# Stage one: attention-times-value matmuls on the tensor engine issued for two heads at a time, with their waits, counts and call sites

A Trainium2 kernel in raw Bass, reviewed for correctness before it was run.

## The reference

~~~python
import numpy as np
import jax
import jax.numpy as jnp
def _softmax(x, axis=-1):
    return jax.nn.softmax(x, axis=axis)
def _gelu(x):
    return jax.nn.gelu(x, approximate=True)
def _silu(x):
    return jax.nn.silu(x)
def _sigmoid(x):
    return jax.nn.sigmoid(x)
def _layernorm(x, axis=-1, eps=1e-05):
    m = jnp.mean(x, axis=axis, keepdims=True)
    v = jnp.var(x, axis=axis, keepdims=True)
    return (x - m) / jnp.sqrt(v + eps)
def _scatter_add(tgt, idx, src, axis=0):
    return tgt.at[idx].add(src)
def _segment_sum(src, seg, n):
    return jax.ops.segment_sum(src, seg, n)
kernel_name = 'mk_seq_preln_d2_jaxref_r4_4008fd'
def setup_inputs(seed: int=0):
    np.random.seed(seed)
    _w = jnp.asarray
    def _L0_attn_setup():
        import jax, jax.numpy as jnp
        import numpy as np
        D_MODEL = 256
        NUM_HEADS = 16
        HEAD_DIM = D_MODEL // NUM_HEADS
        CURVATURE = 1.0
        def _hyperbolic_distance(q, k, c):
            q_norm_sq = jnp.sum(q * q, axis=-1, keepdims=True)
            k_norm_sq = jnp.sum(k * k, axis=-1)[..., None, :]
            qk = jnp.einsum('bhnd,bhmd->bhnm', q, k)
            diff_sq = q_norm_sq + k_norm_sq - 2.0 * qk
            denom = (1.0 - c * q_norm_sq) * (1.0 - c * k_norm_sq)
            denom = jnp.maximum(denom, 1e-06)
            cosh_arg = 1.0 + 2.0 * c * diff_sq / denom
            cosh_arg = jnp.maximum(cosh_arg, 1.0)
            return jnp.arccosh(cosh_arg)
        key = jax.random.key(seed)
        kx, kq, kk, kv, ko = jax.random.split(key, 5)
        B, N = (2, 512)
        s = 1.0 / np.sqrt(D_MODEL)
        return {'x': jax.random.normal(kx, (B, N, D_MODEL), dtype=jnp.float32), 'wq': jax.random.normal(kq, (D_MODEL, D_MODEL), dtype=jnp.float32) * s, 'wk': jax.random.normal(kk, (D_MODEL, D_MODEL), dtype=jnp.float32) * s, 'wv': jax.random.normal(kv, (D_MODEL, D_MODEL), dtype=jnp.float32) * s, 'wo': jax.random.normal(ko, (D_MODEL, D_MODEL), dtype=jnp.float32) * s}
    _L0_attn_in = _L0_attn_setup()
    def _L0_ffn_setup():
        import jax, jax.numpy as jnp
        import numpy as np
        B, S, D = (1, 512, 256)
        E, K, F = (64, 8, 192)
        SF = 192
        C = 128
        ROUTED_SCALE = 1.0
        def _moe_forward(x, router_w, w_gate, w_up, w_down, ws_gate_up, ws_down):
            T = x.shape[0]
            logits = x.astype(jnp.float32) @ router_w.T
            probs = jax.nn.softmax(logits, axis=-1)
            topk_w, topk_ids = jax.lax.top_k(probs, K)
            topk_w = topk_w / jnp.sum(topk_w, axis=-1, keepdims=True)
            topk_w = topk_w.astype(x.dtype)
            N = T * K
            flat_e = topk_ids.reshape(-1)
            flat_w = topk_w.reshape(-1)
            tok = jnp.arange(N) // K
            onehot = flat_e[:, None] == jnp.arange(E)[None, :]
            pos = jnp.cumsum(onehot, axis=0)[jnp.arange(N), flat_e] - 1
            valid = pos < C
            idx = jnp.where(valid, flat_e * C + pos, E * C)
            x_buf = jnp.zeros((E * C + 1, x.shape[1]), x.dtype).at[idx].set(x[tok])
            xb = x_buf[:E * C].reshape(E, C, -1)
            g = jnp.einsum('ecd,edf->ecf', xb, w_gate)
            u = jnp.einsum('ecd,edf->ecf', xb, w_up)
            h = jax.nn.silu(g) * u
            y = jnp.einsum('ecf,efd->ecd', h, w_down).reshape(E * C, -1)
            safe = jnp.where(valid, idx, 0)
            contrib = y[safe] * (flat_w * valid.astype(flat_w.dtype))[:, None]
            routed = jax.ops.segment_sum(contrib, tok, num_segments=T)
            routed = routed * ROUTED_SCALE
            gu = x @ ws_gate_up
            sg, su = (gu[:, :SF], gu[:, SF:])
            shared = jax.nn.silu(sg) * su @ ws_down
            return routed + shared
        key = jax.random.key(seed)
        ks = jax.random.split(key, 7)
        w = 0.02
        return {'hidden_states': jax.random.normal(ks[0], (B, S, D), jnp.float32), 'router_w': jax.random.normal(ks[1], (E, D), jnp.float32) * w, 'w_gate': jax.random.normal(ks[2], (E, D, F), jnp.float32) * w, 'w_up': jax.random.normal(ks[3], (E, D, F), jnp.float32) * w, 'w_down': jax.random.normal(ks[4], (E, F, D), jnp.float32) * w, 'ws_gate_up': jax.random.normal(ks[5], (D, 2 * SF), jnp.float32) * w, 'ws_down': jax.random.normal(ks[6], (SF, D), jnp.float32) * w}
    _L0_ffn_in = _L0_ffn_setup()
    def _L1_attn_setup():
        import jax, jax.numpy as jnp
        import numpy as np
        B, T = (4, 512)
        D_MODEL = 256
        N_HEADS = 8
        HEAD_DIM = 64
        KV_LRANK = 64
        def _orthogonalize_per_head(w):
            chunks = w.reshape(N_HEADS, HEAD_DIM, D_MODEL)
            def ns(m):
                A = m @ m.T
                Bm = 1.5 * jnp.eye(HEAD_DIM, dtype=m.dtype) - 0.5 * A
                return Bm @ m
            return jax.vmap(ns)(chunks).reshape(w.shape)
        key = jax.random.key(seed)
        ks = jax.random.split(key, 6)
        def lin(k, out_dim, in_dim):
            bound = 1.0 / np.sqrt(in_dim)
            return jax.random.uniform(k, (out_dim, in_dim), jnp.float32, -bound, bound)
        Wq = _orthogonalize_per_head(lin(ks[0], N_HEADS * HEAD_DIM, D_MODEL))
        return {'x': jax.random.normal(ks[1], (B, T, D_MODEL), jnp.float32), 'Wq': Wq, 'Wkv_down': lin(ks[2], KV_LRANK, D_MODEL), 'Wk_up': lin(ks[3], N_HEADS * HEAD_DIM, KV_LRANK), 'Wv_up': lin(ks[4], N_HEADS * HEAD_DIM, KV_LRANK), 'Wo': lin(ks[5], D_MODEL, N_HEADS * HEAD_DIM)}
    _L1_attn_in = _L1_attn_setup()
    def _L1_ffn_setup():
        import jax, jax.numpy as jnp
        import numpy as np
        B, T, D = (4, 512, 256)
        H, DH, E, SEL = (8, 64, 5, 2)
        def _topk_mask(logits, k):
            _, idx = jax.lax.top_k(logits, k)
            return jnp.sum(jax.nn.one_hot(idx, logits.shape[-1], dtype=logits.dtype), axis=-2)
        key = jax.random.key(seed)
        ks = jax.random.split(key, 7)
        s = 0.02
        x = jax.random.normal(ks[0], (B, T, D), dtype=jnp.float32)
        Wq = jax.random.normal(ks[1], (D, H * DH), dtype=jnp.float32) * s
        Wk = jax.random.normal(ks[2], (D, H * DH), dtype=jnp.float32) * s
        Ws = jax.random.normal(ks[3], (D, H * E), dtype=jnp.float32) * s
        Wd = jax.random.normal(ks[4], (D, H * E), dtype=jnp.float32) * s
        Wv = jax.random.normal(ks[5], (E, D, DH), dtype=jnp.float32) * s
        Wo = jax.random.normal(ks[6], (E, DH, D), dtype=jnp.float32) * s
        return {'x': x, 'Wq': Wq, 'Wk': Wk, 'Ws': Ws, 'Wd': Wd, 'Wv': Wv, 'Wo': Wo}
    _L1_ffn_in = _L1_ffn_setup()
    _d = {'L0_attn_x': _L0_attn_in['x'], 'L0_attn_wq': _L0_attn_in['wq'], 'L0_attn_wk': _L0_attn_in['wk'], 'L0_attn_wv': _L0_attn_in['wv'], 'L0_attn_wo': _L0_attn_in['wo'], 'L0_ffn_router_w': _L0_ffn_in['router_w'], 'L0_ffn_w_gate': _L0_ffn_in['w_gate'], 'L0_ffn_w_up': _L0_ffn_in['w_up'], 'L0_ffn_w_down': _L0_ffn_in['w_down'], 'L0_ffn_ws_gate_up': _L0_ffn_in['ws_gate_up'], 'L0_ffn_ws_down': _L0_ffn_in['ws_down'], 'L1_attn_Wq': _L1_attn_in['Wq'], 'L1_attn_Wkv_down': _L1_attn_in['Wkv_down'], 'L1_attn_Wk_up': _L1_attn_in['Wk_up'], 'L1_attn_Wv_up': _L1_attn_in['Wv_up'], 'L1_attn_Wo': _L1_attn_in['Wo'], 'L1_ffn_Wq': _L1_ffn_in['Wq'], 'L1_ffn_Wk': _L1_ffn_in['Wk'], 'L1_ffn_Ws': _L1_ffn_in['Ws'], 'L1_ffn_Wd': _L1_ffn_in['Wd'], 'L1_ffn_Wv': _L1_ffn_in['Wv'], 'L1_ffn_Wo': _L1_ffn_in['Wo']}
    _x0 = _d['L0_attn_x']
    _d['L0_attn_x'] = jax.random.normal(jax.random.fold_in(jax.random.key(seed), 1), (8, 512, 256), dtype=_x0.dtype)
    del _x0
    return _d
def reference(L0_attn_x, L0_attn_wq, L0_attn_wk, L0_attn_wv, L0_attn_wo, L0_ffn_router_w, L0_ffn_w_gate, L0_ffn_w_up, L0_ffn_w_down, L0_ffn_ws_gate_up, L0_ffn_ws_down, L1_attn_Wq, L1_attn_Wkv_down, L1_attn_Wk_up, L1_attn_Wv_up, L1_attn_Wo, L1_ffn_Wq, L1_ffn_Wk, L1_ffn_Ws, L1_ffn_Wd, L1_ffn_Wv, L1_ffn_Wo):
    def _L0_attn_ref(x, wq, wk, wv, wo):
        import jax, jax.numpy as jnp
        import numpy as np
        D_MODEL = 256
        NUM_HEADS = 16
        HEAD_DIM = D_MODEL // NUM_HEADS
        CURVATURE = 1.0
        def _hyperbolic_distance(q, k, c):
            q_norm_sq = jnp.sum(q * q, axis=-1, keepdims=True)
            k_norm_sq = jnp.sum(k * k, axis=-1)[..., None, :]
            qk = jnp.einsum('bhnd,bhmd->bhnm', q, k)
            diff_sq = q_norm_sq + k_norm_sq - 2.0 * qk
            denom = (1.0 - c * q_norm_sq) * (1.0 - c * k_norm_sq)
            denom = jnp.maximum(denom, 1e-06)
            cosh_arg = 1.0 + 2.0 * c * diff_sq / denom
            cosh_arg = jnp.maximum(cosh_arg, 1.0)
            return jnp.arccosh(cosh_arg)
        B, N, D = x.shape
        H, Dh = (NUM_HEADS, HEAD_DIM)
        q = (x @ wq.T).reshape(B, N, H, Dh).transpose(0, 2, 1, 3)
        k = (x @ wk.T).reshape(B, N, H, Dh).transpose(0, 2, 1, 3)
        v = (x @ wv.T).reshape(B, N, H, Dh).transpose(0, 2, 1, 3)
        dist = _hyperbolic_distance(q, k, CURVATURE)
        attn = jax.nn.softmax(-dist, axis=-1)
        out = jnp.einsum('bhnm,bhmd->bhnd', attn, v)
        out = out.transpose(0, 2, 1, 3).reshape(B, N, D)
        return out @ wo.T
    def _L0_ffn_ref(hidden_states, router_w, w_gate, w_up, w_down, ws_gate_up, ws_down):
        import jax, jax.numpy as jnp
        import numpy as np
        B, S, D = (1, 512, 256)
        E, K, F = (64, 8, 192)
        SF = 192
        C = 128
        ROUTED_SCALE = 1.0
        def _moe_forward(x, router_w, w_gate, w_up, w_down, ws_gate_up, ws_down):
            T = x.shape[0]
            logits = x.astype(jnp.float32) @ router_w.T
            probs = jax.nn.softmax(logits, axis=-1)
            topk_w, topk_ids = jax.lax.top_k(probs, K)
            topk_w = topk_w / jnp.sum(topk_w, axis=-1, keepdims=True)
            topk_w = topk_w.astype(x.dtype)
            N = T * K
            flat_e = topk_ids.reshape(-1)
            flat_w = topk_w.reshape(-1)
            tok = jnp.arange(N) // K
            onehot = flat_e[:, None] == jnp.arange(E)[None, :]
            pos = jnp.cumsum(onehot, axis=0)[jnp.arange(N), flat_e] - 1
            valid = pos < C
            idx = jnp.where(valid, flat_e * C + pos, E * C)
            x_buf = jnp.zeros((E * C + 1, x.shape[1]), x.dtype).at[idx].set(x[tok])
            xb = x_buf[:E * C].reshape(E, C, -1)
            g = jnp.einsum('ecd,edf->ecf', xb, w_gate)
            u = jnp.einsum('ecd,edf->ecf', xb, w_up)
            h = jax.nn.silu(g) * u
            y = jnp.einsum('ecf,efd->ecd', h, w_down).reshape(E * C, -1)
            safe = jnp.where(valid, idx, 0)
            contrib = y[safe] * (flat_w * valid.astype(flat_w.dtype))[:, None]
            routed = jax.ops.segment_sum(contrib, tok, num_segments=T)
            routed = routed * ROUTED_SCALE
            gu = x @ ws_gate_up
            sg, su = (gu[:, :SF], gu[:, SF:])
            shared = jax.nn.silu(sg) * su @ ws_down
            return routed + shared
        b, s, d = hidden_states.shape
        x = hidden_states.reshape(-1, d)
        out = _moe_forward(x, router_w, w_gate, w_up, w_down, ws_gate_up, ws_down)
        return out.reshape(b, s, d)
    def _L1_attn_ref(x, Wq, Wkv_down, Wk_up, Wv_up, Wo):
        import jax, jax.numpy as jnp
        import numpy as np
        B, T = (4, 512)
        D_MODEL = 256
        N_HEADS = 8
        HEAD_DIM = 64
        KV_LRANK = 64
        def _orthogonalize_per_head(w):
            chunks = w.reshape(N_HEADS, HEAD_DIM, D_MODEL)
            def ns(m):
                A = m @ m.T
                Bm = 1.5 * jnp.eye(HEAD_DIM, dtype=m.dtype) - 0.5 * A
                return Bm @ m
            return jax.vmap(ns)(chunks).reshape(w.shape)
        b, t, _ = x.shape
        q = (x @ Wq.T).reshape(b, t, N_HEADS, HEAD_DIM)
        kv_latent = x @ Wkv_down.T
        k = (kv_latent @ Wk_up.T).reshape(b, t, N_HEADS, HEAD_DIM)
        v = (kv_latent @ Wv_up.T).reshape(b, t, N_HEADS, HEAD_DIM)
        scale = HEAD_DIM ** (-0.5)
        scores = jnp.einsum('bqhd,bkhd->bhqk', q, k) * scale
        attn = jax.nn.softmax(scores, axis=-1)
        out = jnp.einsum('bhqk,bkhd->bqhd', attn, v)
        out = out.reshape(b, t, N_HEADS * HEAD_DIM)
        return out @ Wo.T
    def _L1_ffn_ref(x, Wq, Wk, Ws, Wd, Wv, Wo):
        import jax, jax.numpy as jnp
        import numpy as np
        B, T, D = (4, 512, 256)
        H, DH, E, SEL = (8, 64, 5, 2)
        def _topk_mask(logits, k):
            _, idx = jax.lax.top_k(logits, k)
            return jnp.sum(jax.nn.one_hot(idx, logits.shape[-1], dtype=logits.dtype), axis=-2)
        e, d, dh = Wv.shape
        h = Wq.shape[1] // dh
        b, t, _ = x.shape
        scale = dh ** (-0.5)
        q = (x @ Wq).reshape(b, t, h, dh).transpose(0, 2, 1, 3)
        k = (x @ Wk).reshape(b, t, h, dh).transpose(0, 2, 1, 3)
        gl_v = (x @ Ws).reshape(b, t, h, e)
        wv = _topk_mask(gl_v, SEL) * jax.nn.sigmoid(gl_v)
        xv = jnp.einsum('btd,edk->btek', x, Wv)
        v = jnp.einsum('bthe,btek->bhtk', wv, xv)
        scores = jnp.einsum('bhid,bhjd->bhij', q * scale, k)
        probs = jax.nn.softmax(scores, axis=-1)
        attn = jnp.einsum('bhij,bhjd->bihd', probs, v)
        gl_o = (x @ Wd).reshape(b, t, h, e)
        mask_o = _topk_mask(gl_o, SEL)
        out = jnp.einsum('bthe,bthk,ekd->btd', mask_o, attn, Wo)
        return out
    x = L0_attn_x
    x = x + _L0_attn_ref(_layernorm(x, axis=-1), L0_attn_wq, L0_attn_wk, L0_attn_wv, L0_attn_wo)
    x = x + _L0_ffn_ref(_layernorm(x, axis=-1), L0_ffn_router_w, L0_ffn_w_gate, L0_ffn_w_up, L0_ffn_w_down, L0_ffn_ws_gate_up, L0_ffn_ws_down)
    x = x + _L1_attn_ref(_layernorm(x, axis=-1), L1_attn_Wq, L1_attn_Wkv_down, L1_attn_Wk_up, L1_attn_Wv_up, L1_attn_Wo)
    x = x + _L1_ffn_ref(_layernorm(x, axis=-1), L1_ffn_Wq, L1_ffn_Wk, L1_ffn_Ws, L1_ffn_Wd, L1_ffn_Wv, L1_ffn_Wo)
    return x
_drawn_inputs = setup_inputs
def setup_inputs(seed=0):
    import zlib
    import numpy as np
    out = dict(_drawn_inputs(seed))
    spreads = {}
    factors = {'L0_attn_wq': 7.966,
     'L0_attn_wk': 6.954,
     'L0_ffn_router_w': 8.0,
     'L0_ffn_w_gate': 8.0,
     'L0_ffn_w_up': 8.0,
     'L0_ffn_w_down': 8.0,
     'L0_ffn_ws_gate_up': 3.845,
     'L0_ffn_ws_down': 3.858,
     'L1_attn_Wq': 7.898,
     'L1_attn_Wkv_down': 4.427,
     'L1_attn_Wk_up': 7.813,
     'L1_attn_Wv_up': 4.21,
     'L1_attn_Wo': 4.145,
     'L1_ffn_Wq': 8.0,
     'L1_ffn_Wk': 8.0,
     'L1_ffn_Ws': 6.127,
     'L1_ffn_Wd': 6.743,
     'L1_ffn_Wv': 3.709,
     'L1_ffn_Wo': 3.695}
    for name, (base, spread) in spreads.items():
        noise = np.random.default_rng([zlib.crc32(name.encode()), seed]).standard_normal(out[name].shape)
        drawn = base * np.exp(spread * noise) if base else spread * noise
        out[name] = jnp.asarray(drawn.astype(out[name].dtype))
    for name, factor in factors.items():
        out[name] = (out[name] * factor).astype(out[name].dtype)
    return out
~~~

## The kernel before

This version passed the check below.

Parts that the change does not touch are left out, as marked.

~~~python
from contextlib import ExitStack
import numpy as np
import concourse.bass as bass
from concourse import mybir
F32 = mybir.dt.float32
F32R = mybir.dt.float32r
BF16 = mybir.dt.bfloat16
I32 = mybir.dt.int32
U32 = mybir.dt.uint32
ALU = mybir.AluOpType
ACT = mybir.ActivationFunctionType
AX = mybir.AxisListType.X
P = 128
B, N, D = 8, 512, 256
T = B * N
NT = N // P
DC = D // P
EPS = 1e-5
H0, DH0 = 16, 16
GH = 4
NG = H0 // GH
QV = DH0 + 2
SL = 64
RING = 2 * GH
CLAMP = 1e-6
SURE = 1e-3
E, K, F, CAP = 64, 8, 192, 128
FC = F - P
ROW = D + E
SLOTS = E * CAP
LOW = -3.0e38
H1, DH1, R1 = 8, 64, 64
C1 = H1 * DH1 // P
SE, SEL = 5, 2
SV = SE * DH1
# ... lines 36 to 47 left out
class View:
# ... lines 49 to 57 left out
    def next(self, name, n=1):
        return self.tally(name).add(n)
    def due(self, name, lag, n=1):
        self.value = self.tally(name).add(n, back=lag)
        return not (isinstance(self.value, int) and self.value <= 0)
    def all_due(self, name):
        return self.due(name, 0, 0)
    def enter(self, turn):
        self.turn = turn
# ... lines 67 to 72 left out
WORK_A = DC + 2 * NT + 2 + 4 * NT
WORK_C = NG + DC + NT + DC + 1 + 1 + NT + DC + NT
PER_BATCH = dict(
    x_in=16, res_in=16, var=1, rstd=1, xn=1, signs=1, clamps=1, work=WORK_A + WORK_C,
    work_free=WORK_A + WORK_C, split=NT, scores=2 * H0, scores_free=2 * H0, u=H0, root=H0, w=H0,
    p=H0, pv=H0, o_sb=NG, ao=1, x1=1, var2=1, rstd2=1, xn2=1, mask=1, shifted=1, exps=1,
    weights=1, slots=1, ids_free=1, scattered=16 * NT * K, gu=1, silu=1, hid=1, acc=1,
    xn2_out=16, weights_out=16, acc_out=16,
)
def stage_one(nc, sems, sb, ps, dram, cst, TIDF):
    x_b, xn_b, pw_b, acc_b, table = dram
    TURNS = (B - 2) // 2
# ... lines 85 to 88 left out
    XL = sb("XL", [P, NT, D])
    XN = sb("XN", [P, NT, D])
    XT = sb("XT", [P, DC, N])
    QK = sb("QK", [P, NT, 2 * H0, QV])
    SQ = sb("SQ", [P, NT, 2 * H0 * DH0])
    ST = sb("ST", [P, 2 * H0, SL])
    QT = sb("QT", [P, H0 // 2, N], F32R)
    KT = sb("KT", [P, H0 // 2, N], F32R)
    V = [sb(f"VAL{i}", [P, NT, H0, DH0 + 1]) for i in range(2)]
    TT = sb("TT", [P, RING, NT, N])
    SS = sb("SS", [P, 2, NT, N])
    OS = sb("OS", [P, N])
    AO = sb("AO", [P, NT, D])
    X1 = sb("X1", [P, NT, D])
    XN2 = sb("XN2", [P, NT, D])
    GU = sb("GU", [P, NT, 2 * F])
    LG = sb("LG", [P, NT, E])
    MM = sb("MM", [P, NT, E])
    MK = sb("MK", [P, NT, E])
    MKB = sb("MKB", [P, NT, E], BF16)
    LS = sb("LS", [P, NT, E])
    PW = sb("PW", [P, NT, E])
    V1 = sb("V1", [P, NT, E])
    V2 = sb("V2", [P, NT, E])
    CNT = sb("CNT", [P, E])
    M8 = sb("M8", [P, NT, K])
    K8 = sb("K8", [P, NT, K])
    KO = sb("KO", [P, NT * K])
    IDX = sb("IDX", [P, NT * K], U32)
    TID = sb("TID", [P, NT], U32)
    NR = sb("NR", [P, NT, 2 * H0])
    AM = [sb(f"AM{i}", [P, NT, 2 * H0]) for i in range(2)]
    RR = sb("RR", [P, NT, 2 * H0])
    MX = sb("MX", [P, 2])
    MS = sb("MS", [2, 2])
    SLOW = sb("SLOW", [P, 2])
    SLOWI = [sb(f"SLOWI{i}", [P, 1], I32) for i in range(2)]
    RI = sb("RI", [P, NT, GH])
# ... lines 127 to 131 left out
    SC = [ps(f"SC{i}", [P, 2, N]) for i in range(2)]
    OB = ps("OB", [P, N])
    NQ = ps("NQ", [P, N])
    WK = [ps(f"WK{i}", [P, N]) for i in range(2)]
    def pipeline(eng, first, step, last):
        v = View(sems, per, TURNS)
        v.items = 0
        first(v)
        for g in range(NG):
            step(v, 0, 0, g, False, True)
        with eng.Fori(0, TURNS) as turn:
            v.enter(turn)
            for half in range(2):
                for g in range(NG):
                    step(v, 2 * turn + 1 + half, (1 + half) % 2, g, True, True)
        v.leave()
        for g in range(NG):
            step(v, B - 1, (B - 1) % 2, g, True, False)
        last(v)
    CARRY = {2: ["norm2", "turn2", "logits", "gate_up"], 3: ["turn", "project01", "project23", "norms"]}
    REST = {2: ["gate_up_rest", "slots", "norm"], 3: ["clamps"]}
    OF_BEFORE = ("norm2", "turn2", "logits", "gate_up", "gate_up_rest", "slots")
    def carry(v, parts, names, par, before, after):
        for name in names:
            if name in parts and (before if name in OF_BEFORE else after):
                parts[name](v, 1 - par)
    def bank_of(v):
# ... lines 159 to 161 left out
    with block as block:
        @block.sync
        def _(sp):
# ... lines 165 to 179 left out
            def step(v, b, par, g, before, after):
                if g == 0 and after:
                    sp.wait_ge(sems["xn"], v.next("xn"))
                    sp.dma_start(XL[:], x_b[b + 1]).then_inc(sems["x_in"], 16)
                if g == 0 and before:
                    residual(v, b - 1)
                if g == 2 and before:
                    store_xn(v, b - 1)
                if g == 3 and before:
                    store_rest(v, b - 1)
            def last(v):
# ... lines 191 to 197 left out
        def _(pe):
            def work(v):
                if v.due("work_free", 2):
                    pe.wait_ge(sems["work_free"], v.value)
                return bank_of(v)
# ... lines 203 to 212 left out
                    ins = pe.matmul(bank[:, c0:c0 + n], XT[:, c, j * P:(j + 1) * P], w[:, c, :],
                                    start=(c == 0), stop=(c == DC - 1))
                return ins
            def turn(v, par):
                pe.wait_ge(sems["xn"], v.next("xn"))
                for c in range(DC):
                    transposes(v, XN, c * P)
            def project(j0):
                def run(v, par):
                    operands_in(v)
                    for j in range(j0, j0 + 2):
                        product(work(v), j, wqkv[:, :, 0:2 * D], 2 * D).then_inc(sems["work"], 1)
                        product(work(v), j, wqkv[:, :, 2 * D:3 * D], D).then_inc(sems["work"], 1)
                return run
            def clamps(v, par):
                pe.wait_ge(sems["signs"], v.next("signs"))
                bank = work(v)
                pe.transpose(bank[0:2, 0:P], MX[:], ident[:]).then_inc(sems["work"], 1)
                pe.wait_ge(sems["clamps"], v.next("clamps"))
                bank = work(v)
                pe.matmul(bank[:, 0:2], onesf[0:2, :], MS[:], start=True, stop=True).then_inc(sems["work"], 1)
            def turn_halves(v):
                for j in range(NT):
                    pe.wait_ge(sems["split"], v.next("split"))
                    for side in range(2):
                        for half in range(2):
                            bank = work(v)
                            for r in range(4):
                                h = H0 * side + 2 * (4 * half + r)
                                ins = pe.transpose(bank[:, r * P:(r + 1) * P],
                                                   ST[:, h:h + 2, :].rearrange("p a b -> p (a b)"), ident[:])
                            ins.then_inc(sems["work"], 1)
            def scores(v, h):
                r, pair = SL * (h % 2), h // 2
                for half in range(2):
                    if v.due("scores_free", 2):
                        pe.wait_ge(sems["scores_free"], v.value)
                    for m in range(2):
                        mt = 2 * half + m
                        ins = pe.matmul(SC[half][:, m, :], KT[r:r + 3 * QV, pair, mt * P:(mt + 1) * P],
                                        QT[r:r + 3 * QV, pair, :], start=True, stop=True)
                    if half == 0:
                        ins.then_inc(sems["scores"], 1)
                pe.matmul(NQ[:], selq[r:r + 3 * QV, :], QT[r:r + 3 * QV, pair, :],
                          start=True, stop=True).then_inc(sems["scores"], 1)
            def attend(v, par, h):
                r = 32 * (h % GH)
                if h % GH == 0 and v.due("o_sb", 1):
                    pe.wait_ge(sems["o_sb"], v.value)
                pe.wait_ge(sems["p"], v.next("p"))
                for mt in range(NT):
                    ins = pe.matmul(OB[r:r + DH0 + 1, :], V[par][:, mt, h, :], TT[:, h % RING, mt, :],
                                    start=(mt == 0), stop=(mt == NT - 1))
                ins.then_inc(sems["pv"], 1)
            def turn_group(v):
                if v.all_due("o_sb"):
                    pe.wait_ge(sems["o_sb"], v.value)
                bank = work(v)
                for j in range(NT):
                    ins = pe.transpose(bank[:, j * P:(j + 1) * P], OS[:, j * P:(j + 1) * P], ident[:])
                ins.then_inc(sems["work"], 1)
            def output(v):
                pe.wait_ge(sems["ao"], v.next("ao"))
                for c in range(DC):
                    transposes(v, AO, c * P)
                operands_in(v)
                for j in range(NT):
                    product(work(v), j, wo, D).then_inc(sems["work"], 1)
            def turn2(v, par):
                pe.wait_ge(sems["xn2"], v.next("xn2"))
                for c in range(DC):
                    transposes(v, XN2, c * P)
            def logits(v, par):
                operands_in(v)
                bank = work(v)
                for j in range(NT):
                    ins = product(bank, j, wrt, E, j * E)
                ins.then_inc(sems["work"], 1)
            def gate_up(j0):
                def run(v, par):
                    for j in range(j0, j0 + 2):
                        product(work(v), j, wgu, 2 * F).then_inc(sems["work"], 1)
                return run
            def slots(v, par):
                pe.wait_ge(sems["mask"], v.next("mask"))
                bank = work(v)
                for j in range(NT + 1):
                    for i in range(min(j + 1, NT)):
                        ins = pe.matmul(bank[:, j * E:(j + 1) * E], strict[:] if i == j else ones16[:],
                                        MKB[:, i, :], start=(i == 0), stop=(i == min(j, NT - 1)))
                ins.then_inc(sems["work"], 1)
            def shared(v):
                pe.wait_ge(sems["hid"], v.next("hid"))
                transposes(v, GU, 0)
                transposes(v, GU, F - P)
                operands_in(v)
                for j in range(NT):
                    bank = work(v)
                    pe.matmul(bank[:, 0:D], XT[:, 0, j * P:(j + 1) * P], wdn[:, 0, :], start=True, stop=False)
                    pe.matmul(bank[:, 0:D], XT[P - FC:P, 1, j * P:(j + 1) * P], wdn[P - FC:P, 1, :],
                              start=False, stop=True).then_inc(sems["work"], 1)
            parts = dict(turn=turn, project01=project(0), project23=project(2), clamps=clamps, turn2=turn2,
                         logits=logits, gate_up=gate_up(0), gate_up_rest=gate_up(2), slots=slots)
            def first(v):
                carry(v, parts, CARRY[3] + REST[3], 1, False, True)
                turn_halves(v)
            def step(v, b, par, g, before, after):
                if g == 0:
                    operands_in(v)
                for i in range(GH):
                    scores(v, GH * g + i)
                    if g >= 2:
                        attend(v, par, GH * (g - 2) + i)
                    elif before:
                        attend(v, 1 - par, GH * (NG + g - 2) + i)
                    if g >= 2:
                        carry(v, parts, [CARRY[g][i]], par, before, after)
                if g >= 2 or before:
                    turn_group(v)
                if g == 1 and before:
                    output(v)
                if g >= 2:
                    carry(v, parts, REST[g], par, before, after)
                if g == 3:
                    if before:
                        shared(v)
                    if after:
                        turn_halves(v)
            def last(v):
                for g in (NG - 2, NG - 1):
                    for i in range(GH):
                        attend(v, (B - 1) % 2, GH * g + i)
                    turn_group(v)
                output(v)
                carry(v, parts, CARRY[2] + REST[2], 0, True, False)
                shared(v)
            pipeline(pe, first, step, last)
        @block.vector
        def _(dve):
            slow = [None, None]
            def stats(v, x, i, name):
                for j in range(NT):
                    dve.bn_stats(stat[i][:, j, :], x[:, j, :])
                dve.drain()
                for j in range(NT):
                    dve.bn_aggr(mv[i][:, j, :], stat[i][:, j, :])
                dve.drain()
                dve.tensor_scalar(var[i][:], mv[i][:, :, 1], EPS, None, ALU.add).then_inc(sems[name], 1)
            def normalise(v, out, x, i, name, ready):
                dve.wait_ge(sems[name], v.next(name))
                for j in range(NT):
                    ins = dve.tensor_scalar(out[:, j, :], x[:, j, :], mv[i][:, j, 0:1], rstd[i][:, j:j + 1],
                                            ALU.subtract, ALU.mult)
                ins.then_inc(sems[ready], 1)
            def evacuate(v, dst, view):
                dve.wait_ge(sems["work"], v.next("work"))
                bank = bank_of(v)
                dve.tensor_copy(dst, view(bank)).then_inc(sems["work_free"], 1)
            def heads(lo, hi):
                return lambda bank: bank[:, lo:hi].rearrange("p (h d) -> p h d", d=DH0)
            def norm(v, par):
                normalise(v, XN, XL, 0, "rstd", "xn")
            def turn(v, par):
                for c in range(DC):
                    evacuate(v, XT[:, c, :], lambda bank: bank[:])
            def project(j0):
                def run(v, par):
                    for j in range(j0, j0 + 2):
                        evacuate(v, QK[:, j, :, 0:DH0], heads(0, 2 * D))
                        evacuate(v, V[par][:, j, :, 0:DH0], heads(0, D))
                return run
            def norms(v, par):
                dve.drain()
                qk = QK[:, :, :, 0:DH0].rearrange("p j h d -> p (j h) d")
                sq = SQ[:].rearrange("p j (h d) -> p (j h) d", d=DH0)
                dve.tensor_tensor(sq, qk, qk, ALU.mult)
                dve.drain()
# ... lines 390 to 399 left out
            def clamps(v, par):
                am = AM[par]
                qk = QK[:, :, :, 0:DH0].rearrange("p j h d -> p (j h) d")
                dve.wait_ge(sems["work"], v.next("work"))
                bank = bank_of(v)
# ... lines 405 to 422 left out
                dve.drain()
                dve.tensor_tensor(QK[:, :, q, DH0], NR[:, :, q], RR[:, :, q], ALU.mult)
                dve.tensor_copy(QK[:, :, q, DH0 + 1], RR[:, :, q])
                dve.tensor_scalar(QK[:, :, k, DH0], RR[:, :, k], -0.5, None, ALU.mult)
                dve.scalar_tensor_tensor(QK[:, :, k, DH0 + 1], NR[:, :, k], -0.5, RR[:, :, k], ALU.mult, ALU.mult)
                dve.tensor_tensor(qk, qk, RR[:].rearrange("p j h -> p (j h)").unsqueeze(2).to_broadcast([P, NT * 2 * H0, DH0]),
                                  ALU.mult)
                dve.drain()
# ... lines 431 to 445 left out
            def distances(v, par, h, is_slow):
                tt = TT[:, h % RING]
                if v.due("pv", RING):
                    dve.wait_ge(sems["pv"], v.value)
                if is_slow:
                    aq, den = SQ[:, 0, :], SQ[:, 1, :]
# ... lines 452 to 456 left out
                if is_slow:
                    dve.tensor_scalar(aq, NQ[:], -1.0, 1.0, ALU.mult, ALU.add)
                    dve.drain()
                    for mt in range(NT):
                        dve.tensor_scalar(den, aq, AM[par][:, mt, H0 + h:H0 + h + 1], CLAMP, ALU.mult, ALU.max)
                        dve.drain()
                        dve.reciprocal(den, den)
                        dve.drain()
                        ins = dve.scalar_tensor_tensor(tt[:, mt, :], SC[mt // 2][:, mt % 2, :], 0.0, den,
                                                       ALU.max, ALU.mult)
                        dve.drain()
                        if mt % 2:
                            ins.then_inc(sems["scores_free"], 1)
            def square(v, h):
                if v.due("w", 2):
                    dve.wait_ge(sems["w"], v.value)
                tt, ss = TT[:, h % RING], SS[:, h % 2]
                dve.scalar_tensor_tensor(ss, tt, 2.0, tt, ALU.add, ALU.mult).then_inc(sems["u"], 1)
            def scores(v, par, h):
# ... lines 476 to 485 left out
            def collect(v, g):
                dve.tensor_copy(OS[:], OB[:]).then_inc(sems["o_sb"], 1)
                dve.wait_ge(sems["work"], v.next("work"))
                bank = bank_of(v)
                view = bank[:].rearrange("p (j r d) -> p j r d", j=NT, r=GH)
                dve.reciprocal(RI[:], view[:, :, :, DH0])
                dve.drain()
                out = AO[:].rearrange("p j (h d) -> p j h d", d=DH0)[:, :, GH * g:GH * g + GH, :]
                for j in range(NT):
                    ins = dve.tensor_tensor(out[:, j], view[:, j, :, 0:DH0],
                                            RI[:, j, :].unsqueeze(2).to_broadcast([P, GH, DH0]), ALU.mult)
                ins.then_inc(sems["work_free"], 1)
                if g == NG - 1:
                    dve.drain()
                    dve.sem_inc(sems["ao"], 1)
# ... lines 501 to 593 left out
            def first(v):
                dve.memset(CNT[:], 0.0)
                dve.memset(ST[:], 0.0)
                dve.memset(OB[:], 0.0)
                for i in range(2):
                    dve.memset(V[i][:], 1.0)
# ... lines 600 to 605 left out
            def step(v, b, par, g, before, after):
                for i in range(GH):
                    scores(v, par, GH * g + i)
                    if i < 2:
                        square(v, GH * g + i)
                    if g >= 2:
                        carry(v, parts, [CARRY[g][i]], par, before, after)
                if g >= 2 or before:
                    collect(v, (g - 2) % NG)
                for i in range(2, GH):
                    square(v, GH * g + i)
                if g == 1:
                    if before:
# ... lines 619 to 629 left out
            def last(v):
                dve.wait_ge(sems["pv"], B * H0 - GH)
                collect(v, NG - 2)
                dve.wait_ge(sems["pv"], B * H0)
                collect(v, NG - 1)
                output(v)
                carry(v, parts, CARRY[2] + REST[2], 0, True, False)
# ... lines 637 to 639 left out
        def _(act):
            def roots(v, g):
                for h in range(GH * g, GH * g + GH):
                    act.wait_ge(sems["u"], v.next("u"))
                    act.activation(SS[:, h % 2], SS[:, h % 2], ACT.Sqrt).then_inc(sems["root"], 1)
            def numerators(v, g):
                for h in range(GH * g, GH * g + GH):
                    act.wait_ge(sems["w"], v.next("w"))
                    act.activation(TT[:, h % RING], TT[:, h % RING], ACT.Ln, bias=1.0)
                    act.drain()
                    act.activation(TT[:, h % RING], TT[:, h % RING], ACT.Exp, scale=-1.0).then_inc(sems["p"], 1)
            def route(v):
                act.wait_ge(sems["shifted"], v.next("shifted"))
# ... lines 653 to 655 left out
            def step(v, b, par, g, before, after):
                if g >= 2 or before:
                    act.preload_act_table_set("natural_log_exp_and_others")
                    numerators(v, (g - 2) % NG)
                if g == 3 and before:
                    route(v)
                roots(v, g)
            def last(v):
                act.preload_act_table_set("natural_log_exp_and_others")
                numerators(v, NG - 2)
                numerators(v, NG - 1)
                route(v)
            pipeline(act, lambda v: None, step, last)
        @block.gpsimd
        def _(pool):
# ... lines 671 to 689 left out
            def step(v, b, par, g, before, after):
                for i in range(GH):
                    h = GH * g + i
                    pool.wait_ge(sems["root"], v.next("root"))
                    tt = TT[:, h % RING].rearrange("p a b -> p (a b)")
                    ss = SS[:, h % 2].rearrange("p a b -> p (a b)")
                    pool.tensor_tensor(tt, tt, ss, ALU.add).then_inc(sems["w"], 1)
                    if g == 3 and before:
                        if i == 0:
                            pool.wait_ge(sems["slots"], v.next("slots"))
                            pool.sem_inc(sems["slots_seen"], 1)
                        scatter_tile(v, i)
                if g == 1 and before:
                    rsqrt(v, 1, "var2", "rstd2")
                if g == 1 and after:
                    rsqrt(v, 0, "var", "rstd")
                if g == 3 and before:
                    scattered(v)
            def last(v):
# ... lines 709 to 712 left out
UN = 4
PER_EXPERT = dict(
    added=16, x_tr=1, xe=1, gu_e=1, sg=1, h_e=1, h_tr=1, he=1, y=1, ys=1, idx=1,
)
def stage_two(nc, sems, sb, ps, dram, ident):
    row_d, acc_d, slot_d, w_gu, w_dn = dram
    TURNS = E // UN - 2
# ... lines 720 to 722 left out
    WG = [sb(f"WG{i}", [P, DC, 2 * F]) for i in range(UN)]
    WD = [sb(f"WD{i}", [P, 2, D]) for i in range(UN)]
    XG = [sb(f"XG{i}", [P, ROW]) for i in range(UN)]
    IG = [sb(f"IG{i}", [P, 1], U32) for i in range(UN)]
    IA = [sb(f"IA{i}", [P, 1], U32) for i in range(UN)]
    XE = [sb(f"XE{i}", [P, DC, P]) for i in range(2)]
    SG = [sb(f"SG{i}", [P, F]) for i in range(2)]
    HS = [sb(f"HS{i}", [P, F]) for i in range(2)]
    HE = [sb(f"HE{i}", [P, 2, P]) for i in range(2)]
    YS = [sb(f"YS{i}", [P, D]) for i in range(2)]
    SI = sb("SI", [E, CAP], U32)
    SF = sb("SF", [E, CAP])
    IDS = sb("IDS", [P, E], U32)
# ... lines 736 to 752 left out
    with nc.Block() as block:
        @block.sync
        def _(sp):
            def step(v, e, u, before, after):
                if v.due("y", UN):
                    sp.wait_ge(sems["y"], v.value)
                sp.dma_start(WG[u][:], w_gu[e].rearrange("(c p) n -> p c n", p=P)).then_inc(sems[f"weights_in{u}"], 16)
# ... lines 760 to 764 left out
        def _(pool):
# ... lines 766 to 770 left out
            def add(v, u):
                if v.due("added", 16, 16):
                    pool.wait_ge(sems["added"], v.value)
                pool.sem_inc(sems["slots_seen"], 1)
# ... lines 775 to 791 left out
        def _(pe):
# ... lines 793 to 808 left out
            def down(v, u):
                pe.wait_ge(sems["he"], v.next("he"))
                if v.due("ys", 2):
                    pe.wait_ge(sems["ys"], v.value)
                pe.matmul(y_ps[u % 2][:, 0:D], HE[u % 2][:, 0, :], WD[u][:, 0, :], start=True, stop=False)
# ... lines 814 to 828 left out
        def _(act):
            def step(v, e, u, before, after):
                act.wait_ge(sems["gu_e"], v.next("gu_e"))
                if v.due("h_e", 2):
                    act.wait_ge(sems["h_e"], v.value)
                act.activation(SG[u % 2][:], g_ps[u % 2][:, 0:F], ACT.Silu).then_inc(sems["sg"], 1)
                act.wait_ge(sems["h_tr"], v.next("h_tr"))
                if v.due("y", 2):
                    act.wait_ge(sems["y"], v.value)
                act.activation(HE[u % 2][:].rearrange("p a b -> p (a b)"), h_ps[u % 2][:, 0:2 * P], ACT.Copy)\
# ... lines 839 to 841 left out
        def _(dve):
# ... lines 843 to 848 left out
            def weigh(v, e, u):
                dve.wait_ge(sems["y"], v.next("y"))
                if v.due("added", 32, 16):
                    dve.wait_ge(sems["added"], v.value)
                dve.tensor_scalar(YS[u % 2][:], y_ps[u % 2][:, 0:D], XG[u][:, bass.ds(D + e, 1)], None,
# ... lines 854 to 863 left out
            def step(v, e, u, before, after):
# ... lines 865 to 869 left out
                dve.wait_ge(sems["sg"], v.next("sg"))
                if v.due("h_tr", 2):
                    dve.wait_ge(sems["h_tr"], v.value)
                dve.tensor_tensor(HS[u % 2][:], SG[u % 2][:], g_ps[u % 2][:, F:2 * F], ALU.mult)\
# ... lines 874 to 877 left out
UNITS = H1 * NT
# ... lines 879 to 890 left out
STREAM = [(0, "fetch", 0, None), (31, "hand_over", 0, None)]
EVERY_TURN = OUT_1 + PREP_2 + OUT_2 + PREP_1
D_ITEMS = sum(p[3] == "D" for p in EVERY_TURN)
A_ITEMS = sum(p[3] == "A" for p in EVERY_TURN)
# ... lines 895 to 899 left out
def stage_three(nc, sems, sb, ps, dram, w, ident):
    x_b, out_b = dram
    TURNS = B - 3
# ... lines 903 to 906 left out
    XL = sb("XL1", [P, NT, D])
    XR = sb("XR1", [P, NT, D])
    XO = sb("XO1", [P, NT, D])
    XN = sb("XN1", [P, NT, D])
    XT = sb("XT1", [P, DC, N])
    LT = sb("LT1", [R1, N])
    AT = sb("AT1", [P, C1, N])
    AO = sb("AO1", [P, NT, H1 * DH1])
    AH = [sb(f"AH{i}", [P, NT, DH1]) for i in range(2)]
    GO = sb("GO", [P, NT, SV])
    GT = sb("GT", [P, NT, SV])
    XV = sb("XV", [P, NT, SV])
    QT = {k: sb(f"QT{k}", [P, C1, N]) for k in (1, 2)}
    KT = {k: sb(f"KT{k}", [P, C1, N]) for k in (1, 2)}
    VN = {k: sb(f"VN{k}", [P, NT, H1 * DH1]) for k in (1, 2)}
    VM = [sb(f"VM{i}", [P, NT, DH1]) for i in range(2)]
    PR = [sb(f"PR{i}", [P, N]) for i in range(2)]
    PT = [sb(f"PT{i}", [P, NT, P]) for i in range(2)]
    NM = sb("NM", [P, 2])
    SM = sb("SM", [P, 2, NT])
    RS = sb("RS", [P, NT])
    GL = sb("GL", [P, NT * 2 * H1, SE])
    CN = sb("CN", [P, NT * 2 * H1, SE])
    CM = sb("CM", [P, SE - 1, NT * 2 * H1, SE - 1])
    SIG = sb("SIG", [P, NT, H1, SE])
    WV = sb("WV", [P, NT, H1, SE])
    MO = sb("MO", [P, NT, H1, SE])
# ... lines 934 to 937 left out
    S = [ps(f"S{i}", [P, N]) for i in range(2)]
    TP = [ps(f"TP{i}", [P, N]) for i in range(2)]
    OP = [ps(f"OP{i}", [P, NT, P]) for i in range(2)]
    BD, BA = ps("BD", [P, N]), ps("BA", [P, N])
# ... lines 942 to 949 left out
    def passes(eng, parts, unit=None, begin=None, end=None, ends_turn=None):
        v = View(sems, PER_BATCH_1, TURNS)
        def carry(b, table, u):
            for at, part, i, reader in table:
                if at == u and part in parts:
                    parts[part](v, i, b)
        def alone(b, table):
            for u in range(UNITS):
                carry(b, table, u)
        def run(kind, before, after, *tables):
            if begin and before is None:
                begin(v, kind)
            for u in range(UNITS):
                if unit:
                    unit(v, kind, u, before, after)
                for b, table in tables:
                    carry(b, table, u)
            if end and after is None:
                end(v, kind)
        alone(0, PREP_1)
# ... lines 970 to 988 left out
    with nc.Block() as block:
        @block.sync
        def _(sp):
# ... lines 992 to 995 left out
            def stats(v, second, b):
                v.tally("normed").add(1)
                if isinstance(b, int) and b == 0 and not second:
                    if v.all_due("normed"):
                        sp.wait_ge(sems["normed"], v.value)
# ... lines 1001 to 1006 left out
            def hand_over(v, i, b):
                if isinstance(b, int) and b == 0:
                    if v.all_due("normed"):
                        sp.wait_ge(sems["normed"], v.value)
# ... lines 1011 to 1031 left out
        def _(pe):
            def item(v, reader):
                name = "free_" + reader.lower()
                if v.due(name, 1):
                    pe.wait_ge(sems[name], v.value)
                return BD if reader == "D" else BA
# ... lines 1038 to 1125 left out
            def turn(v, u):
# ... lines 1127 to 1129 left out
                ins.then_inc(sems["turned_" + "da"[u % 2]], 1)
            def attend(v, kind, u):
                h, j = u // NT, u % NT
                if j == 0:
                    if v.due("head", 2):
                        pe.wait_ge(sems["head"], v.value)
                    if kind == 2:
# ... lines 1137 to 1145 left out
            def unit(v, kind, u, before, after):
                turn(v, u)
                if u + 2 < UNITS:
                    scores(v, kind, u + 2)
                elif after:
                    scores(v, after, u + 2 - UNITS)
                if u > 0:
                    attend(v, kind, u - 1)
                elif before:
                    attend(v, before, UNITS - 1)
            def end(v, kind):
                attend(v, kind, UNITS - 1)
            pe.wait_ge(sems["loaded1"], 16 * len(loads))
            passes(pe, dict(
# ... lines 1160 to 1169 left out
        def _(act):
# ... lines 1171 to 1181 left out
            def numerators(v, u):
                h, j = u // NT, u % NT
                if j == 0:
                    if v.due("head", 2):
                        act.wait_ge(sems["head"], v.value)
                act.wait_ge(sems["peak"], v.next("peak"))
                if u % 2 == 0:
                    if v.due("turned_d", 1):
                        act.wait_ge(sems["turned_d"], v.value)
                act.activation(PR[u % 2][:], S[u % 2][:], ACT.Exp, bias=NM[:, u % 2:u % 2 + 1],
# ... lines 1192 to 1194 left out
            def unit(v, kind, u, before, after):
                if u + 1 < UNITS:
                    numerators(v, u + 1)
                elif after:
                    numerators(v, 0)
                if u % 2:
                    act.wait_ge(sems["turned_a"], v.next("turned_a"))
                    if v.due("pv_a", 1):
                        act.wait_ge(sems["pv_a"], v.value)
                    act.activation(PT[1][:], TP[1][:].rearrange("p (m n) -> p m n", m=NT), ACT.Copy)\
# ... lines 1205 to 1212 left out
        def _(dve):
# ... lines 1214 to 1224 left out
            def stats(v, second, b):
                x = XR if second else XL
                if not second:
                    dve.wait_ge(sems["xl_in"], v.next("xl_in", 16))
                if v.due("normed", 1):
                    dve.wait_ge(sems["normed"], v.value)
                for j in range(NT):
# ... lines 1232 to 1257 left out
            def values_of_experts(v, j, b):
                if j == 0 and v.all_due("vh"):
                    dve.wait_ge(sems["vh"], v.value)
                dve.wait_ge(sems["item_d"], v.next("item_d"))
# ... lines 1262 to 1265 left out
            def choose(v, i, b):
# ... lines 1267 to 1282 left out
                if i == 3:
                    count = CN[:].rearrange("p (j s h) e -> p j s h e", j=NT, s=2)
                    if v.due("vh", H1, H1):
                        dve.wait_ge(sems["vh"], v.value)
                    if v.all_due("gadd"):
# ... lines 1288 to 1392 left out
def build(nc, x, wqkv_t, wo_t, wr_t, w_gu, w_dn, ws_gu, ws_dn, l1w, out):
    names = sorted(PER_BATCH) + sorted(PER_EXPERT) + sorted(PER_BATCH_1) + ["loaded", "made", "slots_seen", "filled", "slots_in", "slots_f", "slots_t", "slots_i", "loaded1", "primed1"] \
        + [f"weights_in{u}" for u in range(UN)] + [f"rows_in{u}" for u in range(UN)]
    with ExitStack() as top:
        sems = {n: top.enter_context(nc.semaphore(n)) for n in names}
        def const(name, shape, dt=F32):
            return top.enter_context(nc.sbuf_tensor(name, shape, dt))
        row_d = nc.dram_tensor("rows", [T + CAP, ROW], F32, kind="Internal").ap()
        acc_d = nc.dram_tensor("stream", [T + CAP, D], F32, kind="Internal").ap()
        slot_d = nc.dram_tensor("slot_tokens", [SLOTS + NT * K * P, 1], U32, kind="Internal").ap()
# ... lines 1403 to 1409 left out
        with ExitStack() as one:
            def sb(name, shape, dt=F32):
                return one.enter_context(nc.sbuf_tensor(name, shape, dt))
            def ps(name, shape, dt=F32):
                return one.enter_context(nc.psum_tensor(name, shape, dt))
# ... lines 1415 to 1425 left out
        with ExitStack() as two:
            stage_two(nc, sems, lambda n, sh, dt=F32: two.enter_context(nc.sbuf_tensor(n, sh, dt)),
                      lambda n, sh, dt=F32: two.enter_context(nc.psum_tensor(n, sh, dt)),
                      (row_d, acc_d, slot_d, w_gu, w_dn), ident)
        with ExitStack() as three:
            stage_three(nc, sems, lambda n, sh, dt=F32: three.enter_context(nc.sbuf_tensor(n, sh, dt)),
                        lambda n, sh, dt=F32: three.enter_context(nc.psum_tensor(n, sh, dt)),
                        (by_batch(acc_d[0:T, :]), out.rearrange("b (j p) d -> b p j d", p=P)), l1w, ident)
def setup(nc, sems, sb, cst, tidf, weights, dram):
# ... lines 1435 to 1438 left out
    with ExitStack() as own:
        zero = own.enter_context(nc.sbuf_tensor("zero", [P, ROW], F32))
        selw = own.enter_context(nc.sbuf_tensor("selw", [P, P], F32))
        none = own.enter_context(nc.sbuf_tensor("none", [E, CAP], U32))
        numi = own.enter_context(nc.sbuf_tensor("numi", [P, NT + E + 1 + NT * K], I32))
# ... lines 1444 to 1496 left out
def kernel(**inputs):
# ... lines 1498 to 1516 left out
    args = {k: nc.dram_tensor(k, list(v.shape), mybir.dt.from_np(v.dtype), kind="ExternalInput").ap()
            for k, v in arrays.items()}
    l1w = {k: args.pop(k) for k in list(args) if k[-1] in "12"}
    out = nc.dram_tensor("out", [B, N, D], F32, kind="ExternalOutput").ap()
# ... lines 1521 to 1524 left out
~~~

## The change

The attention-value product of a head uses only 17 output columns of the PE array, so one head alone leaves most of the array idle. The change handles two adjacent heads together and alternates their matmuls, which land in different 32-partition quadrants of `OB`, so that neighbouring instructions use different column groups and can overlap. It waits once for two `p` increments and signals `pv` once by two. The totals that the other engines count stay the same.

~~~diff
--- before.py
+++ after.py
@@ -254,17 +254,18 @@
                     if half == 0:
                         ins.then_inc(sems["scores"], 1)
                 pe.matmul(NQ[:], selq[r:r + 3 * QV, :], QT[r:r + 3 * QV, pair, :],
                           start=True, stop=True).then_inc(sems["scores"], 1)
-            def attend(v, par, h):
-                r = 32 * (h % GH)
-                if h % GH == 0 and v.due("o_sb", 1):
+            def attend_pair(v, par, h0):
+                if h0 % GH == 0 and v.due("o_sb", 1):
                     pe.wait_ge(sems["o_sb"], v.value)
-                pe.wait_ge(sems["p"], v.next("p"))
+                pe.wait_ge(sems["p"], v.next("p", 2))
                 for mt in range(NT):
-                    ins = pe.matmul(OB[r:r + DH0 + 1, :], V[par][:, mt, h, :], TT[:, h % RING, mt, :],
-                                    start=(mt == 0), stop=(mt == NT - 1))
-                ins.then_inc(sems["pv"], 1)
+                    for h in (h0, h0 + 1):
+                        r = 32 * (h % GH)
+                        ins = pe.matmul(OB[r:r + DH0 + 1, :], V[par][:, mt, h, :], TT[:, h % RING, mt, :],
+                                        start=(mt == 0), stop=(mt == NT - 1))
+                ins.then_inc(sems["pv"], 2)
             def turn_group(v):
                 if v.all_due("o_sb"):
                     pe.wait_ge(sems["o_sb"], v.value)
                 bank = work(v)
@@ -320,12 +321,12 @@
                 if g == 0:
                     operands_in(v)
                 for i in range(GH):
                     scores(v, GH * g + i)
-                    if g >= 2:
-                        attend(v, par, GH * (g - 2) + i)
-                    elif before:
-                        attend(v, 1 - par, GH * (NG + g - 2) + i)
+                    if i % 2 and g >= 2:
+                        attend_pair(v, par, GH * (g - 2) + i - 1)
+                    elif i % 2 and before:
+                        attend_pair(v, 1 - par, GH * (NG + g - 2) + i - 1)
                     if g >= 2:
                         carry(v, parts, [CARRY[g][i]], par, before, after)
                 if g >= 2 or before:
                     turn_group(v)
@@ -339,10 +340,10 @@
                     if after:
                         turn_halves(v)
             def last(v):
                 for g in (NG - 2, NG - 1):
-                    for i in range(GH):
-                        attend(v, (B - 1) % 2, GH * g + i)
+                    for i in range(0, GH, 2):
+                        attend_pair(v, (B - 1) % 2, GH * g + i)
                     turn_group(v)
                 output(v)
                 carry(v, parts, CARRY[2] + REST[2], 0, True, False)
                 shared(v)
~~~

## The check

The check is the build for the chip, then a run in the instruction-level simulator with its race detector on. The run must end, and the outputs must be finite and agree with the reference within bounds. The ways it can end:

A. it passes
B. a data race: two accesses to the same memory (SBUF, PSUM or DRAM) that nothing orders, a PSUM bank conflict among them
C. a semaphore race: a wait that different increments can meet, or an increment or clear that is not ordered with a wait and can change what the wait sees
D. deadlock or hang: instructions wait on each other for ever, whether the build finds the cycle, the simulator stops, or the run times out
E. NaN or inf turns up in an output or on the way
F. wrong values: finite, but they differ from the reference by more than the check allows
G. a read of memory that was never written or still holds another tile's data, or an access out of bounds
H. the build refuses the kernel: no space, an operand or instruction that the hardware rules do not allow, or a check of the builder such as low-precision accumulation
I. the chip stops the program with an error

## The review, before the run

**PSUM `OB`.** The pair writes at `r = 32 * (h % GH)`, which is quadrants 0 and 1 or quadrants 2 and 3. Each output is 17 partitions by one bank. Two groups are now open in one bank, each with its own `start=(mt == 0)`. The Trainium skill's PSUM page makes the region cleared by a starting matmul the bank times the written quadrants, so neither start erases the other's sum. Safe.

**`OB` against `collect`.** The `o_sb` wait is taken when `h0 % GH == 0`, once per group as before. Safe.

**Totals.** `p` is taken with `v.next("p", 2)`, eight pairs per batch, which makes 16 = `H0`. `pv` rises by 2 for each pair, also 16. `last` runs pairs 0 and 2 of two groups, so its four pairs cover the eight remaining heads. DVE's final waits, `B * H0 - GH` and `B * H0`, can be reached. The last matmul of the pair follows all the others in PE order, so one increment covers both heads. An increment of 2 on a compute instruction is new in the code shown, and a builder refusal is a small possibility.

**`TT` and `V`.** They are read with the same indices as before, and waiting for two `p` covers both heads. Safe.

**When `pv` rises, relative to `scores`.** This place deserves the least trust. The call moved from every `i` to odd `i`, after `scores(v, GH * g + i)`. Three waits have to be set against that.

1. PE `scores` has one set of score banks, `SC[0]` and `SC[1]`. Each half runs `v.due("scores_free", 2)`. Half 0 of head h is count 2h+1, so it waits for 2h-1, meaning DVE has released half 0 of head h-1.
2. DVE releases a half when it has moved those scores into `tt = TT[:, h % RING]`. Before that, `distances` runs `if v.due("pv", RING): dve.wait_ge(sems["pv"], v.value)`. With `RING = 8`, head h waits for `pv >= h - 7`, so head h-8 must have been attended.
3. The lag is exact. `collect` copies `OB` with no `pv` wait of its own and relies on the fourth head's ring wait to cover the whole of group g-2.

Trace of the first batch:

- Steps g=0 and g=1 (heads 0 to 7): h-7 is at most 0, so DVE never waits on `pv`, and with `before` False PE attends nothing. Both proceed.
- Step g=2, i=0: PE issues `scores(8)`, whose waits are for `scores_free` 15 and 16 from head 7. These are met. The old code then attended head 0 and raised `pv` to 1. The new code attends nothing at i=0, and `carry` of "norm2" does nothing on PE.
- DVE at head 8 waits for `pv >= 1`. `pv` is 0.
- PE at i=1 enters `scores(9)`, whose half 0 waits for `scores_free >= 17`. That is head 8's first half, which DVE releases only after its `pv` wait.
- PE's `attend_pair(v, par, 0)`, the first source of any `pv`, comes after `scores(9)` in PE's program order.

So PE waits for DVE to release head 8's scores, and DVE waits for PE to attend head 0. Neither instruction can be passed, since both engines issue in order. No other engine raises `pv` or `scores_free`. ACT and GpSimd can finish `p` for heads 0 to 3, but that does not help. The slow branch of `distances` has the same `pv` wait ahead of its `scores_free` increments, so it does not escape either.

The stall falls in the prologue, before `eng.Fori`. No `attend_pair` matmul executes, so interleaving or value effects cannot show first. Attending the pair before the even head's successor is scored would avoid it, as would a deeper `TT` ring. With eight slots and one `SC` set there is no slack for one head of delay.

**Numerics, shapes, uninitialised reads.** Each head keeps its accumulation order over `mt`, with no new dtype or slice. `OB` is still cleared by `dve.memset(OB[:], 0.0)`.

Chances: A 2%, B 1%, C 1%, D 92%, E 0%, F 1%, G 0%, H 3%, I 0%.

Forecast: D.

## The result

The version deadlocked.

~~~text
DeadlockException: Deadlock detected!
simulate(): machine quiescent with 56 timeline(s) still parked — deadlock:
  core 0 I-17440: parked on SemWait { wait: SyncWait { sync_type: semaphore, id: 134, ant_name: Some("xn"), wait_mode: sem_ge_reg, wait_value: None, wait_reg: Some("SP_tmp_139") }, receive_overhead_ns: 0 }
  core 0 I-2881: parked on SemWait { wait: SyncWait { sync_type: semaphore, id: 111, ant_name: Some("pv"), wait_mode: sem_ge_imm, wait_value: Some(1), wait_reg: None }, receive_overhead_ns: 11 }
  core 0 I-414: parked on DeviceAcquire { device: Engine { engine: PE, component: WAIT_STAGE }, role: OTHER, parts: DeviceParts { mask: 65535, mode: 0 } }
  core 0 I-414: parked on SemWait { wait: SyncWait { sync_type: semaphore, id: 118, ant_name: Some("scores_free"), wait_mode: sem_ge_imm, wait_value: Some(17), wait_reg: None }, receive_overhead_ns: 29 }
  core 0 I-415: parked on DeviceAcquire { device: Engine { engine: PE, component: WAIT_STAGE }, role: OTHER, parts: DeviceParts { mask: 65535, mode: 0 } }
  core 0 I-417: parked on DeviceAcquire { device: Engine { engine: PE, component: WAIT_STAGE }, role: OTHER, parts: DeviceParts { mask: 65535, mode: 0 } }
  core 0 I-418: parked on DeviceAcquire { device: Engine { engine: PE, component: WAIT_STAGE }, role: OTHER, parts: DeviceParts { mask: 65535, mode: 0 } }
  core 0 I-419: parked on DeviceAcquire { device: Engine { engine: PE, component: WAIT_STAGE }, role: OTHER, parts: DeviceParts { mask: 65535, mode: 0 } }
  core 0 I-421: parked on DeviceAcquire { device: Engine { engine: PE, component: WAIT_STAGE }, role: OTHER, parts: DeviceParts { mask: 65535, mode: 0 } }
  core 0 I-422: parked on DeviceAcquire { device: Engine { engine: PE, component: WAIT_STAGE }, role: OTHER, parts: DeviceParts { mask: 65535, mode: 0 } }
  core 0 I-423: parked on DeviceAcquire { device: Engine { engine: PE, component: WAIT_STAGE }, role: OTHER, parts: DeviceParts { mask: 65535, mode: 0 } }
  core 0 I-427: parked on DeviceAcquire { device: Engine { engine: PE, component: ISSUE_QUEUE }, role: OTHER, parts: DeviceParts { mask: 65535, mode: 0 } }
  core 0 I-427: parked on DeviceAcquire { device: Engine { engine: PE, component: SEQ }, role: OTHER, parts: DeviceParts { mask: 65535, mode: 0 } }
  core 0 I-6857: parked on SemWait { wait: SyncWait { sync_type: semaphore, id: 124, ant_name: Some("u"), wait_mode: s
~~~

## The repair

A later version passed the same check. Against the failing version:

~~~diff
--- before.py
+++ after.py
@@ -315,23 +315,23 @@
             parts = dict(turn=turn, project01=project(0), project23=project(2), clamps=clamps, turn2=turn2,
                          logits=logits, gate_up=gate_up(0), gate_up_rest=gate_up(2), slots=slots)
             def first(v):
                 carry(v, parts, CARRY[3] + REST[3], 1, False, True)
                 turn_halves(v)
             def step(v, b, par, g, before, after):
                 if g == 0:
                     operands_in(v)
                 for i in range(GH):
+                    if i % 2 == 0 and g >= 2:
+                        attend_pair(v, par, GH * (g - 2) + i)
+                    elif i % 2 == 0 and before:
+                        attend_pair(v, 1 - par, GH * (NG + g - 2) + i)
                     scores(v, GH * g + i)
-                    if i % 2 and g >= 2:
-                        attend_pair(v, par, GH * (g - 2) + i - 1)
-                    elif i % 2 and before:
-                        attend_pair(v, 1 - par, GH * (NG + g - 2) + i - 1)
                     if g >= 2:
                         carry(v, parts, [CARRY[g][i]], par, before, after)
                 if g >= 2 or before:
                     turn_group(v)
                 if g == 1 and before:
                     output(v)
                 if g >= 2:
                     carry(v, parts, REST[g], par, before, after)
                 if g == 3:
~~~

## Why

**Placement.** The stall is in the prologue of `pipeline`, where `step` runs with `before` False, at g = 2 and heads 8 and 9.

- PE, in code order: i=0 issues `scores(v, 8)` and attends nothing. i=1 issues `scores(v, 9)`, and only then `attend_pair(v, par, 0)`. That pair is the first raiser of `pv`, since steps 0 and 1 attend nothing while `before` is False.
- DVE, in code order: for head 8, `distances` first runs `if v.due("pv", RING):` with its wait. The `scores_free` increments come afterwards, as the printed slow branch shows.

**Arithmetic.** For head 8, `due` counts 9 with lag `RING = 8`, so DVE waits for `pv >= 1`. For head h, the first half of PE's `scores` is count 2h+1 with lag 2. Head 9 therefore waits for 19 - 2 = 17.

The tool prints both numbers: `pv` with `wait_value: Some(1)`, and `scores_free` with `wait_value: Some(17)`. Eight heads release 16, and the 17th is head 8's first half.

**Cycle.** PE waits at `scores(9)` for DVE to release head 8. DVE waits at head 8 for PE's attend of head 0, which stands behind `scores(9)` in PE's program.

Before the change, `attend(0)` stood between `scores(8)` and `scores(9)`, and that version passed. The change delayed the first attend by one head, past a wait with no slack.

The other parked entries fit as consequences. PE instructions queue for `WAIT_STAGE`, `ISSUE_QUEUE` and `SEQ`. The `u` wait is ACT's, and DVE's `square` for head 8 cannot raise it. SP waits for a later `xn`.

**The repair.** The lines `if i % 2 == 0 and g >= 2:` and `elif i % 2 == 0 and before:`, with their calls, now stand ahead of `scores(v, GH * g + i)`. At g = 2 the pair (0, 1) is attended before `scores(8)`, so `pv` reaches 2. Heads 8 and 9 need 1 and 2. The pair (2, 3) comes before `scores(10)`, and heads 10 and 11 need 3 and 4.

The moved pair waits for `p >= 2`. That rests on heads 0 and 1 and, since ACT runs `roots` of groups 0 and 1 before these numerators, on heads 2 to 7 as well. PE issued the `scores` of all eight in the two steps before, so no new cycle closes there. This first pair takes no `o_sb` wait, since the count of 1 with lag 1 gives 0. For later groups the `o_sb` wait is already met, because `turn_group` at the end of the preceding step takes `all_due("o_sb")`.

This cures the order itself; no wait is removed. Dropping `- 1` from the head index only follows from i now being even. The alternating matmuls, `v.next("p", 2)`, the `pv` increment of 2 and the loop in `last` are untouched by the repair and were not the fault.

**Not settled.** The tool's semaphore-wait entries have no engine field: I-414 is also listed under engine PE and the `xn` wait uses register `SP_tmp_139`, but the owners of the `pv` and `u` waits are taken from the code. The list is cut off. The fast branch of DVE's `scores` is left out, so which branch parked is not shown. Placing the pair between the even and the odd `scores` should also break the cycle by the same counts (not run). Whether pairing saves time is not shown. The increment of 2 on a matmul passed the build and the simulator in the repaired version; it was not tried on a chip.

## On a chip

It would hang a chip too: the cycle lies in the kernel's own semaphore waits, and the tensor-engine page of the Trainium skill lets only weight loads be pulled ahead while matmuls keep program order, so the later pair cannot pass `scores(9)`. The skill's hang-debugging page names unsatisfiable semaphore waits as a cause of hangs; this version was not run on a chip.

## The review in hindsight

The review was right, and the deciding step was to place both engines' instructions in order at g=2 and put numbers on their waits: "DVE at head 8 waits for `pv >= 1`. `pv` is 0." against "half 0 waits for `scores_free >= 17`". Both numbers are in the tool's message.

There is one real flaw, in the suggested fixes: "as would a deeper `TT` ring". The review's own third point says that `collect` has no `pv` wait and relies on the ring wait of the group's fourth head. With `RING = 12`, head 4g+3 would wait only for `pv >= 4g-8`, while `collect` of group g-2 needs 4g-4. On the lines printed, a deeper ring alone would let DVE copy `OB` before its matmuls are done (not run); `collect` would need its own `pv` wait. The other suggestion, attending the pair before the even head's successor is scored, agrees with the order that the repair restores.

## What to carry to other kernels

When work is batched so that a signal rises once per pair instead of once per item, recount every ring and bank wait at the first trip where it is active; right totals do not show that each increment comes early enough. Write down both engines' instruction order around that trip and check that the raiser of each wait stands ahead of anything that depends on the waiter. Batch by moving the later item's work earlier where its inputs allow it, as the repair did, if the ring has no spare slot for a delay.
